# A change to a kernel

A Trainium2 kernel in raw Bass. Each change is traced through the code before it is run; then its result is given, and at the end why.

## The inputs

From the reference program:

~~~python
kernel_name = 'mk_gps_d1_gnn_r32_85af66'
~~~

The reference program's inputs, by name, type and shape:

~~~text
x: float32 [3125, 256]
src: int32 [50000]
dst: int32 [50000]
L0_gnn_W1: float32 [256, 128]
L0_gnn_b1: float32 [128]
L0_gnn_W2: float32 [128, 256]
L0_gnn_b2: float32 [256]
L0_mix_t: float32 [4]
L0_mix_w_qkv: float32 [256, 384]
L0_mix_mem_kv: float32 [2, 4, 32, 4]
L0_mix_w_out: float32 [128, 256]
L0_mix_b_out: float32 [256]
L0_mix_g_out: float32 [256]
L0_mix_g_pre: float32 [256]
L0_ffn_router_w: float32 [8, 256]
L0_ffn_w1: float32 [8, 256, 256]
L0_ffn_b1: float32 [8, 256]
L0_ffn_w2: float32 [8, 256, 256]
L0_ffn_b2: float32 [8, 256]
~~~

## The kernel

This version passes the check below. Parts that the changes do not touch are left out, as marked.

~~~python
from contextlib import ExitStack
import concourse.bass as bass
from concourse import mybir
ALU = mybir.AluOpType
ACT = mybir.ActivationFunctionType
AX = mybir.AxisListType
F32 = mybir.dt.float32
BF16 = mybir.dt.bfloat16
F16 = mybir.dt.float16
F32R = mybir.dt.float32r
I32 = mybir.dt.int32
P = 128
NODES, DIM, HID, EDGES = 3125, 256, 128, 50000
HEADS, HEAD_DIM, MEM = 4, 32, 4
EXPERTS = 8
W = 5
PT = 125
C = 5
SLOTS = C * W
WINDOWS = NODES // W
EDGE_TILES = -(-EDGES // P)
TCH = -(-EDGE_TILES // P)
TLAST = EDGE_TILES - (TCH - 1) * P
STEPS = 1024
CH = STEPS // P
KEYS = SLOTS * W
NO_NODE = 4000
NO_KEY = 1000.0
UNIT = 8
GROUP = 4
GROUPS = P // GROUP
QKV = 3 * HID
assert EDGE_TILES + WINDOWS - 1 <= STEPS and SLOTS * PT == NODES
class Steps:
    def __init__(self, eng, sem):
        self.eng, self.sem, self.n, self.base = eng, sem, 0, 0
    def did(self, ins):
        ins.then_inc(self.sem, 1)
        self.n += 1
    def wait(self):
        self.eng.wait_ge(self.sem, self.base + self.n)
    def enter(self, i, per):
        self.start, self.per, self.base = self.n, per, i * per
    def leave(self, count):
        assert self.n - self.start == self.per, (self.n - self.start, self.per)
        self.n, self.base = self.start + count * self.per, 0
def gps_layer(nc, x, src, dst, gnn_w1, gnn_b1, gnn_w2, gnn_b2, w_qkv, mem_kv, w_out, b_out, g_out,
              g_pre, router_w, moe_w1, moe_b1, moe_w2, moe_b2, out, dbg=None):
    ctx = ExitStack()
    with ctx:
        def sb(name, shape, dt, scope=ctx):
            return scope.enter_context(nc.sbuf_tensor(name, shape, dt))
        def sem(name):
            return ctx.enter_context(nc.semaphore(name))
        psA, psB, psC, psD = (ctx.enter_context(nc.psum_tensor(f"ps{n}", [P, 1024], F32)) for n in "ABCD")
        ident = sb("ident", [P, P], F32)
# ... lines 57 to 64 left out
        acc = sb("acc", [P, SLOTS, DIM], F32)
        hs = sb("hs", [P, SLOTS, HID], F32)
        dinv = sb("dinv", [P, SLOTS], F32)
        key = sb("key", [P, STEPS + P + 2 * UNIT], BF16)
        brow = sb("brow", [P, STEPS + P + 2 * UNIT], BF16)
        ones_row = sb("ones_row", [1, P], F32)
        hs_max = sb("hs_max", [P, 1], F32)
        top_hs = sb("top_hs", [1, 4], F32)
        scale = sb("scale", [P, 2], F32)
        sel = sb("sel", [P, CH, WINDOWS], F16)
        b1_all = sb("b1_all", [P, HID], F32)
        b2_all = sb("b2_all", [P, DIM], F32)
        w2g = sb("w2g", [P, DIM], F32)
        stats = sb("stats", [P, SLOTS, 6], F32)
        mv = sb("mv", [P, SLOTS, 2], F32)
        rstd = sb("rstd", [P, SLOTS], F32)
        small = sb("small", [P, 4, SLOTS], F32)
        wr = sb("wr", [P, 2, EXPERTS], F32)
        rw_nat = sb("rw_nat", [EXPERTS, DIM], F32)
        eb2 = sb("eb2", [EXPERTS, DIM], F32)
        eb1_nat = sb("eb1_nat", [2 * EXPERTS, P], F32)
        eb1 = sb("eb1", [P, 2 * EXPERTS], F32)
        comb = sb("comb", [P, SLOTS, EXPERTS], F32)
        with ExitStack() as st:
# ... lines 89 to 147 left out
                w_raw = sb("w_raw", [P, 2, EXPERTS, 2, DIM], F32, raw)
            w_lo = sb("w_lo", [P, 2, EXPERTS, 2, DIM], F32R, st)
            tok = sb("tok", [P, W, DIM], F32, st)
            tokT_hi = sb("tokT_hi", [P, 2, SLOTS * PT], F32R, st)
            tokT_lo = sb("tokT_lo", [P, 2, SLOTS * PT], F32R, st)
# ... lines 153 to 158 left out
            logit = sb("logit", [P, SLOTS, EXPERTS], F32, st)
# ... lines 160 to 163 left out
            combT = sb("combT", [EXPERTS, 2, 4 * PT], F32, st)
        pads = sem("pads")
        consts = sem("consts")
        in_edges = sem("in_edges")
        in_x = sem("in_x")
        in_w = sem("in_w")
        in_moe = sem("in_moe")
        v_ = sem("vector_steps")
        a_ = sem("scalar_steps")
        ident_ok = sem("ident_ok")
        q_ready = sem("q_ready")
        q_spread = sem("q_spread")
        q_used = sem("q_used")
# ... lines 177 to 213 left out
        tok_ok = sem("tok_ok")
        tok_added = sem("tok_added")
        tt_hi = sem("tt_hi")
        tt_lo = sem("tt_lo")
# ... lines 218 to 223 left out
        wr_ok = sem("wr_ok")
# ... lines 225 to 238 left out
        hs_ok = sem("hs_ok")
        hs_hi = sem("hs_hi")
        hs_lo = sem("hs_lo")
        max_ok = sem("max_ok")
        max_in = sem("max_in")
# ... lines 244 to 254 left out
        block = ctx.enter_context(nc.Block())
        TOKEN_PARTS = ((0, 0, W, psA[:, 0:W * P]), (1, 0, 3, psA[:, W * P:8 * P]), (1, 3, W, psC[:, 512:512 + 2 * P]))
# ... lines 257 to 259 left out
        def _(sp):
            full = (TCH - 1) * P
            n_last = EDGES // P - full
            tail = EDGES - (EDGES // P) * P
            sp.wait_ge(pads, 3)
            for e_sb, e in ((e_dst, dst), (e_src, src)):
                sp.dma_start(e_sb[:, 0:TCH - 1, :], e[0:full * P].rearrange("(c p e) -> p c e", p=P, e=P)).then_inc(in_edges, 16)
                sp.dma_start(e_sb[0:n_last, TCH - 1, :], e[full * P:(full + n_last) * P].rearrange("(p e) -> p e", e=P)).then_inc(in_edges, 16)
                sp.dma_start(e_sb[n_last:n_last + 1, TCH - 1, 0:tail], e[(full + n_last) * P:EDGES].rearrange("(p e) -> p e", p=1)).then_inc(in_edges, 16)
            ends = dst[0:(EDGES // P) * P].rearrange("(t e) -> t e", e=P)[:, P - 1:P]
            sp.dma_start(prev_dst[1:P, 0:1], ends[0:P - 1, :], allow_slow_non_contiguous=True).then_inc(in_edges, 16)
            for c in range(1, TCH):
                k = P if c < TCH - 1 else TLAST
                sp.dma_start(prev_dst[0:k, c:c + 1], ends[c * P - 1:c * P - 1 + k, :],
                             allow_slow_non_contiguous=True).then_inc(in_edges, 16)
            for lo, hi in ((0, 112), (112, PT)):
                sp.dma_start(acc_v[lo:hi], x_v[lo:hi]).then_inc(in_x, 16)
            loads = [
                (wcat[:, :, 0:HID], gnn_w1.rearrange("(k p) f -> p k f", p=P)),
# ... lines 279 to 291 left out
                (eb1_nat[:, :], moe_b1.rearrange("e (h p) -> (e h) p", p=P)),
            ]
            for to, frm in loads:
                sp.dma_start(to, frm).then_inc(in_w, 16)
            assert len(loads) == 15
            sp.wait_ge(summed, 2 * CH + 1)
            for i, w in enumerate((moe_w1, moe_w2)):
                sp.dma_start(w_raw[:, i, :, :, :].rearrange("p e k f -> p (e k) f"), w.rearrange("e (k p) f -> p (e k) f", p=P)).then_inc(in_moe, 16)
            out_v = out.rearrange("(c p m) f -> p c (m f)", p=PT, m=W)
            for c in range(C):
                group = min((W * c + W - 1) // 4, 6)
                sp.wait_ge(y_free, 2 + EXPERTS * (group + 1))
                for lo, hi in ((0, 112), (112, PT)):
                    sp.dma_start(out_v[lo:hi, c], acc_v[lo:hi, c]).then_inc(s_out, 16)
            sp.wait_ge(s_out, 32 * C)
            if dbg:
                for n, (wait, ap, to) in enumerate(dbg(locals_)):
                    if n == 0:
                        sp.wait_ge(*wait)
                    sp.dma_start(to, ap).then_inc(s_dbg, 16)
                sp.wait_ge(s_dbg, 16 * (n + 1))
        IN_W = 16 * 15
        IN_EDGES = 16 * 10
        @block.gpsimd
        def _(pool):
# ... lines 317 to 329 left out
            for i in range(2):
                pool.wait_ge(w_hi_ok, i + 1)
                pool.tensor_tensor(w_lo[:, i], w_raw[:, i], w_hi[:, i].bitcast(F32), ALU.subtract).then_inc(w_lo_ok, 1)
        CONSTS = 9
        @block.vector
        def _(v):
# ... lines 336 to 340 left out
            st.did(v.tensor_scalar(prev_w[:], prev_dst[:], 1.0 / W, -0.4, ALU.mult, ALU.add))
            v.tensor_scalar(ident[:], ident_row[:], ident_col[:], None, ALU.is_equal).then_inc(ident_ok, 1)
            st.wait()
            st.did(v.scalar_tensor_tensor(q_r[:], dst_w[:], -float(W), e_dst[:], ALU.mult, ALU.add))
# ... lines 345 to 358 left out
            st.wait()
            v.nop().then_inc(q_ready, 1)
            v.wait_ge(q_spread, 1)
            v.tensor_tensor(outside[:], psA[:], iota_s[:], ALU.not_equal).then_inc(q_used, 1)
# ... lines 363 to 397 left out
            for n in range(SLOTS):
                v.tensor_scalar(xn[0:PT, n, :], acc[0:PT, n, :], mv[0:PT, n, 0:1], rstd[0:PT, n:n + 1],
                                ALU.subtract, ALU.mult).then_inc(xn_ok, 1)
            v.wait_ge(in_w, IN_W)
            for k in range(2):
# ... lines 403 to 413 left out
            v.wait_ge(proj_q, SLOTS)
            v.tensor_reduce(kmax[0:PT, :], qkv[0:PT, :, HID:2 * HID].rearrange("p n f -> p f n"), AX.X, ALU.max).then_inc(mixdve, 1)
            v.tensor_reduce(kmax_col[:, 1:2], mem_k[:], AX.X, ALU.max).then_inc(mixdve, 1)
            v.wait_ge(mixpe, 1)
            st.did(v.tensor_reduce(kmax_col[:, 0:1], psA[:, 0:PT], AX.X, ALU.max))
# ... lines 419 to 421 left out
            st.wait()
            v.tensor_scalar(kmax_mat[:], ident[:], 0.0, kmax_col[:, 0:1], ALU.mult, ALU.add).then_inc(mixdve, 1)
            qv = qkv[0:PT, :, 0:HID].rearrange("p n (h d) -> p n h d", h=HEADS)
            qr = qred[0:PT, :].rearrange("p (n h) -> p n h", h=HEADS)
            qr_b = qr.unsqueeze(3).to_broadcast([PT, SLOTS, HEADS, HEAD_DIM])
            st.did(v.tensor_reduce(qr, qv, AX.X, ALU.max))
            st.wait()
            v.tensor_tensor(qv, qv, qr_b, ALU.subtract).then_inc(qs_ok, 1)
            v.wait_ge(mixpe, 2)
            kv_ = qkv[0:PT, :, HID:2 * HID]
            v.tensor_tensor(kv_, kv_, psA[0:PT, 256:256 + HID].unsqueeze(1).to_broadcast([PT, SLOTS, HID]),
                            ALU.subtract).then_inc(mixdve, 1)
            v.tensor_copy(memvT[:, 0:P], psB[0:MEM, 256:256 + P]).then_inc(mixdve, 1)
            st.did(v.tensor_copy(memkT[:], psB[0:MEM, 0:P]))
            st.wait()
            v.tensor_tensor(memkT[:], memkT[:], psA[0:MEM, 256:256 + HID], ALU.subtract).then_inc(mixdve, 1)
            v.memset(memvT[:, P:P + 1], 1.0).then_inc(mixdve, 1)
            v.memset(ctx_m[:], 0.0).then_inc(mixdve, 1)
# ... lines 440 to 452 left out
            for h in range(HEADS):
                s = slice(h * HEAD_DIM, (h + 1) * HEAD_DIM)
                v.tensor_scalar(ctx_m[s, s], ctx_sb[s, s], zinv[s, :], HEAD_DIM ** -0.5, ALU.mult, ALU.mult).then_inc(mixdve, 1)
            v.wait_ge(mixpe, 4)
            v.tensor_copy(ctxT[:], psB[:, 0:P]).then_inc(mixdve, 1)
            v.wait_ge(wr_in, 1)
            v.tensor_copy(wr[:], psD[:, 0:2 * EXPERTS].rearrange("p (k e) -> p k e", k=2)).then_inc(wr_ok, 1)
            v.tensor_copy(eb1[:], psD[:, 128:128 + 2 * EXPERTS]).then_inc(wr_ok, 1)
            v.wait_ge(mixpe, 5)
            v.tensor_copy(wmix[:], psB[:, 256:256 + DIM]).then_inc(mixdve, 1)
            for n in range(SLOTS):
                v.wait_ge(mo_in, n + 1)
                v.tensor_tensor(mix[0:PT, n, :], psC[0:PT, 512 * (n % 2):512 * (n % 2) + DIM], bout_all[0:PT, :], ALU.add).then_inc(mo_ok, 1)
            v.wait_ge(mss_ok, 1)
            st.did(v.tensor_scalar(small[0:PT, 3, :], small[0:PT, 3, :], 1e-12, 1.0 / DIM ** 0.5, ALU.max, ALU.mult))
# ... lines 468 to 475 left out
            st.wait()
            v.tensor_tensor(acc[0:PT], acc[0:PT], b2_all[0:PT, :].unsqueeze(1).to_broadcast([PT, SLOTS, DIM]), ALU.add).then_inc(mixdone, 1)
            def hot_unit(slot, column):
                cols = bass.ds(column, UNIT)
                for hot, n, val in ((hot_b, P, brow), (hot_k, KEYS, key)):
                    v.tensor_tensor(hot[:, slot], iota_j[:, 0:n, :].unsqueeze(1).to_broadcast([P, 2, n, GROUP]),
                                    val[:, cols].rearrange("p (g s) -> p g s", g=2).unsqueeze(2).to_broadcast([P, 2, n, GROUP]),
                                    ALU.is_equal).then_inc(hot_ready, 1)
            def make_scale(layer):
                st.did(v.tensor_reduce(hs_max[0:PT, :], hs[0:PT].rearrange("p n f -> p (n f)"), AX.X, ALU.max,
                                       apply_absolute_value=True))
                st.wait()
                v.nop().then_inc(max_ok, 1)
                v.wait_ge(max_in, layer + 1)
                st.did(v.tensor_reduce(top_hs[:, 0:1], psD[0:1, 768:768 + PT], AX.X, ALU.max))
                st.wait()
                st.did(v.tensor_scalar(top_hs[:, 0:1], top_hs[:, 0:1], 2.0 ** -90, None, ALU.max))
                st.wait()
                bits = top_hs[:, :].bitcast(I32)
                st.did(v.tensor_scalar(bits[:, 1:2], bits[:, 0:1], 0xFF << 23, None, ALU.bitwise_and))
                st.wait()
                st.did(v.tensor_scalar(bits[:, 2:3], bits[:, 1:2], -1.0, float((2 * 127 + 14) << 23), ALU.mult, ALU.add))
                st.did(v.tensor_scalar(bits[:, 3:4], bits[:, 1:2], float((14 - 7) << 23), None, ALU.subtract))
                st.wait()
                v.nop().then_inc(pow_ok, 1)
                v.wait_ge(pow_in, layer + 1)
                st.did(v.tensor_copy(scale[:, :], psD[:, 896:898]))
                st.wait()
                v.nop().then_inc(scale_ok, 1)
            def hs_low(c, n):
                v.wait_ge(hs_hi, n + 1)
                v.scalar_tensor_tensor(hs2[0:PT, bass.ds(W * c, W), 1, :], hs[0:PT, bass.ds(W * c, W), :], scale[0:PT, 0:1],
                                       hs2[0:PT, bass.ds(W * c, W), 0, :], ALU.mult, ALU.subtract).then_inc(hs_lo, 1)
            v.nop().then_inc(sums_free, 2)
            v.nop().then_inc(merge_used, 1)
            v.nop().then_inc(hs_ok, 1)
            v.nop().then_inc(g2_ok, 2)
            v.wait_ge(mixdone, 1)
            v.wait_ge(proj_h, SLOTS)
            st.wait()
            def hot_units(count, chunk, first, g):
                with v.Fori(0, count) as i:
                    for u in range(2):
                        v.wait_ge(built, 4 * i + 2 * (first + u + 1) + g)
                        hot_unit(u, 2 * UNIT * i + P * chunk + UNIT * (first + u))
            hot_units(9, 0, 0, 0)
            make_scale(0)
            with v.Fori(0, C) as c:
                hs_low(c, c)
            for layer in range(2):
                k0, g0 = CH * layer, GROUPS * (1 + CH * layer)
                def two_chunks(kp, last):
                    for par in range(2):
                        if not (last and par):
                            hot_units(7 if last else 8, 2 * kp + par + 1, 2, 2 * GROUPS * kp + (g0 + GROUPS * par))
                        v.wait_ge(hi_ok, 2 * kp + (k0 + par + 1))
                        hi_p, lo_p = (part2[:, part, bass.ds(2 * kp + par, 1), :].rearrange("p a f -> p (a f)") for part in range(2))
                        v.scalar_tensor_tensor(lo_p, (psB, psC)[par][:, 0:W * HID], 1.0 / P, hi_p, ALU.mult, ALU.subtract).then_inc(sums_free, 1)
                with v.Fori(0, CH // 2 - layer) as kp:
                    two_chunks(kp, False)
                if layer:
                    two_chunks(CH // 2 - 1, True)
                def post_of(c):
                    dv = dinv[0:PT, bass.ds(W * c, W)].unsqueeze(2).to_broadcast([PT, W, HID])
                    v.wait_ge(merged, c + (C * layer + 1))
                    v.scalar_tensor_tensor(post_v, psD[0:PT, 0:W * HID].rearrange("p (d f) -> p d f", d=W), scale[0:PT, 1:2],
                                           hs[0:PT, bass.ds(W * c, W), :], ALU.mult, ALU.add).then_inc(merge_used, 1)
                    v.wait_ge(merge_used, c + (C * layer + 2))
                    return dv
                post_v = post[0:PT, :].rearrange("p (d f) -> p d f", d=W)
                if layer == 0:
                    with v.Fori(0, C) as c:
                        st.enter(c, 2)
                        v.wait_ge(hs_ok, c + 1)
                        dv = post_of(c)
                        st.did(v.tensor_tensor(post_v, post_v, dv, ALU.mult))
                        st.wait()
                        st.did(v.tensor_tensor(post_v, post_v, b1_all[0:PT, :].unsqueeze(1).to_broadcast([PT, W, HID]), ALU.add))
                        st.wait()
                        v.scalar_tensor_tensor(hs[0:PT, bass.ds(W * c, W), :], post_v, 0.0, dv, ALU.max, ALU.mult).then_inc(hs_ok, 1)
                        st.leave(C)
                    v.wait_ge(hs_ok, C + 1)
                    make_scale(1)
                    with v.Fori(0, C) as c:
                        hs_low(c, c + C)
            def token_low(c):
                v.wait_ge(tt_hi, 3 * c + 3)
                for k, d0, d1, ps in TOKEN_PARTS:
                    cols = bass.ds(W * PT * c + PT * d0, PT * (d1 - d0))
                    v.tensor_tensor(tokT_lo[:, k, cols].rearrange("p (d q) -> p d q", q=PT), ps.rearrange("p (d q) -> p d q", q=P)[:, :, 0:PT],
                                    tokT_hi[:, k, cols].bitcast(F32).rearrange("p (d q) -> p d q", q=PT), ALU.subtract).then_inc(tt_lo, 1)
            def block(c, before):
                if before is not None:
                    v.wait_ge(at_in, c + 1)
                    v.wait_ge(tok_ok, c)
                dv = post_of(c)
                v.tensor_tensor(post_v, post_v, dv, ALU.mult).then_inc(post_ok, 1)
                a = acc[0:PT, bass.ds(W * c, W), :]
                if before is not None:
                    b = acc[0:PT, bass.ds(W * before, W), :]
                    v.tensor_tensor(b, b, tok[0:PT], ALU.add).then_inc(tok_added, 1)
                v.wait_ge(g2_in, c + 2)
                v.tensor_tensor(a[:, 0:4, :], psB[0:PT, :].rearrange("p (d f) -> p d f", d=4), a[:, 0:4, :], ALU.add).then_inc(g2_ok, 1)
                v.tensor_tensor(a[:, 4:5, :], psC[0:PT, 0:DIM].rearrange("p (d f) -> p d f", d=1), a[:, 4:5, :], ALU.add).then_inc(g2_ok, 1)
                v.wait_ge(g2_ok, 2 * c + 4)
                for d in range(W):
                    st.did(v.bn_stats(stats[0:PT, d, :], a[:, d, :]))
                st.wait()
                for d in range(W):
                    st.did(v.bn_aggr(mv[0:PT, d, :], stats[0:PT, d, :]))
                st.wait()
                v.tensor_scalar(small[0:PT, 2, 0:W], mv[0:PT, 0:W, 1], 1e-5, None, ALU.add).then_inc(var_ok, 1)
                if before is not None:
                    token_low(before)
                v.wait_ge(std_ok, c + 2)
                st.did(v.reciprocal(rstd[0:PT, 0:W], small[0:PT, 3, 0:W]))
                st.wait()
                if before is not None:
                    v.wait_ge(tok_added, c)
                for d in range(W):
                    ins = v.tensor_scalar(tok[0:PT, d, :], a[:, d, :], mv[0:PT, d, 0:1], rstd[0:PT, d:d + 1], ALU.subtract, ALU.mult)
                    if d < W - 1:
                        st.did(ins)
                ins.then_inc(tok_ok, 1)
            layer = 1
            v.nop().then_inc(tt_lo, 6)
            block(0, None)
            with v.Fori(0, C - 1) as i:
                st.enter(i, 3 * W)
                block(i + 1, i)
                st.leave(C - 1)
            v.wait_ge(tok_ok, C)
            st.did(v.tensor_tensor(acc[0:PT, W * (C - 1):SLOTS, :], acc[0:PT, W * (C - 1):SLOTS, :], tok[0:PT], ALU.add))
            token_low(C - 1)
            v.wait_ge(logit_in, 1)
            st.did(v.tensor_copy(logit[0:PT], psD[0:PT, 512:512 + SLOTS * EXPERTS].rearrange("p (n e) -> p n e", e=EXPERTS)))
            st.wait()
            for n in range(SLOTS):
                st.did(v.max(top[0:PT, n, :], logit[0:PT, n, :]))
            st.wait()
            for n in range(SLOTS):
                st.did(v.max_index(topi[0:PT, n, :], top[0:PT, n, :], logit[0:PT, n, :]))
            v.tensor_tensor(prob[0:PT], logit[0:PT], top[0:PT, :, 0:1].to_broadcast([PT, SLOTS, EXPERTS]), ALU.subtract).then_inc(lg_ok, 1)
            st.wait()
            for j in range(2):
# ... lines 621 to 640 left out
            def add_bias2(g, n0, tiles):
                v.wait_ge(eb_in, g + 1)
                a = acc[0:PT, bass.ds(n0, tiles), :]
                v.tensor_tensor(a, a, (psC, psD)[g % 2][0:PT, 0:DIM * tiles].rearrange("p (t f) -> p t f", f=DIM), ALU.add).then_inc(eb_ok, 1)
            st.wait()
            for g in range(7):
                add_bias2(g, 4 * g, 4 if g < 6 else 1)
            v.wait_ge(eb_ok, 7)
            def take(base, n0, tiles, f):
                v.wait_ge(down, base + (f + 3))
                v.wait_ge(y_free, base + (f + 2))
                for t in range(tiles):
                    a = acc[0:PT, bass.ds(n0 + t, 1), :].rearrange("p a f -> p (a f)")
                    cw = comb[0:PT, bass.ds(n0 + t, 1), f:f + 1].rearrange("p a e -> p (a e)")
                    y = v.scalar_tensor_tensor(a, (psC, psD)[f % 2][0:PT, DIM * t:DIM * t + DIM], cw, a, ALU.mult, ALU.add)
                y.then_inc(y_free, 1)
            def expert_group(base, n0, tiles, size):
                for e in range(EXPERTS + 1):
                    if e < EXPERTS:
                        v.wait_ge(down, base + (e + 1))
                        for h in range(2):
                            v.wait_ge(h_hi_ok, 2 * base + (2 * e + h + 1))
                            v.tensor_tensor(h_lo[:, e % 2, h, 0:size], g_sb[:, e % 2, h, 0:size], h_hi[:, e % 2, h, 0:size].bitcast(F32),
                                            ALU.subtract).then_inc(h_lo_ok, 1)
                    if e:
                        take(base, n0, tiles, e - 1)
            v.nop().then_inc(y_free, 2)
            v.nop().then_inc(h_lo_ok, 4)
            with v.Fori(0, 6) as g:
                expert_group(EXPERTS * g, 4 * g, 4, 4 * PT)
            expert_group(6 * EXPERTS, 24, 1, PT + 1)
        @block.tensor
        def _(pe):
# ... lines 674 to 701 left out
            def transposes(n):
                pe.wait_ge(xn_ok, n + 1)
                if n >= 2:
                    pe.wait_ge(xt_ok, n - 1)
                for k in range(2):
                    m = pe.transpose(psB[:, 512 * (n % 2) + P * k:512 * (n % 2) + P * k + PT], xn[0:PT, n, P * k:P * k + P], ident[0:PT, 0:PT])
                m.then_inc(xt_in, 1)
            def project(n):
                if n == 0:
                    pe.wait_ge(wcat_ok, 2)
                pe.wait_ge(xt_ok, n + 1)
                if n >= 2:
                    pe.wait_ge(proj_h, n - 1)
                    pe.wait_ge(proj_q, n - 1)
                for k in range(2):
                    m = pe.matmul(psC[0:PT, 512 * (n % 2):512 * (n % 2) + 512], xnT[:, n % 2, k, :], wcat[:, k, :], start=(k == 0), stop=(k == 1))
                m.then_inc(proj, 1)
# ... lines 719 to 736 left out
            pe.wait_ge(mixdve, 13)
            pe.transpose(psB[:, 0:P], ctx_m[:], ident[:, :]).then_inc(mixpe, 1)
            pe.wait_ge(mixdve, 14)
            pe.matmul(psB[:, 256:256 + DIM], ctxT[:], wout[:], start=True, stop=True).then_inc(mixpe, 1)
            pe.wait_ge(qs_ok, 2)
            def q_transpose(n):
                if n >= 2:
                    pe.wait_ge(qt_ok, n - 1)
                pe.transpose(psD[:, 512 * (n % 2):512 * (n % 2) + PT], qkv[0:PT, n, 0:HID], ident[0:PT, 0:PT]).then_inc(qt_in, 1)
            for k in range(2):
                pe.transpose(psD[:, EXPERTS * k:EXPERTS * k + EXPERTS], rw_nat[:, P * k:P * k + P], ident[0:EXPERTS, 0:EXPERTS])
            pe.transpose(psD[:, 128:128 + 2 * EXPERTS], eb1_nat[:], ident[0:2 * EXPERTS, 0:2 * EXPERTS]).then_inc(wr_in, 1)
            pe.wait_ge(mixpe, 5)
            pe.wait_ge(mixdve, 15)
            pe.wait_ge(wr_ok, 2)
            q_transpose(0)
            for n in range(SLOTS):
# ... lines 754 to 756 left out
                if n >= 2:
                    pe.wait_ge(mo_ok, n - 1)
                pe.matmul(psC[0:PT, 512 * (n % 2):512 * (n % 2) + DIM], qT[:, n % 2, :], wmix[:], start=True, stop=True).then_inc(mo_in, 1)
            def build(g, j, slot):
                if j % 2 == 0:
                    pe.wait_ge(hot_ready, g + 2)
                bank = 512 * (j % 2)
                for q in range(GROUP):
                    m = pe.matmul(psA[:, bank + KEYS * q:bank + KEYS * q + KEYS], hot_b[:, slot, j % 2, :, q], hot_k[:, slot, j % 2, :, q],
                                  start=True, stop=True)
                m.then_inc(built, 1)
            def add_slot(par, a, start):
                ca = counts5[0:PT, par, a, :, :]
                ha = hs2[0:PT, a, :, :]
                for d in range(W):
                    for part in range(2):
                        m = pe.matmul((psB, psC)[par][:, HID * d:HID * d + HID], ca[:, d, :], ha[:, part, :],
                                      start=start and part == 0 and d % 4 == 0, stop=part == 1, skip_group_check=True)
                return m
            def merge(c, used):
                pe.wait_ge(merge_used, used)
                for lo, hi in ((0, 512), (512, W * HID)):
                    for k in range(CH):
                        for part in range(2):
                            m = pe.matmul(psD[0:PT, lo:hi], sel[:, k, bass.ds(PT * c, PT)], part2[:, part, k, lo:hi],
                                          start=(k == 0 and part == 0), stop=(k == CH - 1 and part == 1))
                m.then_inc(merged, 1)
            pe.nop().then_inc(built, 4)
            pe.nop().then_inc(down, 2)
            pe.wait_ge(consts, 9)
            pe.nop().then_inc(at_in, 1)
            pe.nop().then_inc(g2_in, 1)
            pe.nop().then_inc(summed, 1)
            pe.wait_ge(mo_ok, SLOTS)
            with pe.Fori(0, 8) as i:
                for j in range(4):
                    pe.wait_ge(counts_ok, 4 * i + j + 1)
                    build(4 * i + j, j, j // 2)
            for layer in range(2):
                k0, g0 = CH * layer, GROUPS * (1 + CH * layer)
                pe.wait_ge(max_ok, layer + 1)
                pe.transpose(psD[0:1, 768:768 + PT], hs_max[0:PT, :], ident[0:PT, 0:PT]).then_inc(max_in, 1)
                pe.wait_ge(pow_ok, layer + 1)
                pe.matmul(psD[:, 896:898], ones_row[:, :], top_hs[:, 2:4], start=True, stop=True).then_inc(pow_in, 1)
                pe.wait_ge(hs_lo, C * (layer + 1))
                def two_chunks(kp, last):
                    for par in range(2):
                        pe.wait_ge(counts_ok, 2 * GROUPS * kp + (g0 + GROUPS * par + 2))
                        pe.wait_ge(sums_free, 2 * kp + (k0 + par + 1))
                        add_slot(par, 0, True)
                        due = 1
                        for j in range(0 if last and par else GROUPS):
                            g = 2 * GROUPS * kp + (g0 + GROUPS * par + j)
                            pe.wait_ge(counts_ok, g + 1)
                            build(g, j, j // 2 % 2)
                            while GROUPS * due < (SLOTS - 2) * (j + 1):
                                add_slot(par, due, False)
                                due += 1
                        for a in range(due, SLOTS):
                            m = add_slot(par, a, False)
                        m.then_inc(summed, 1)
                with pe.Fori(0, CH // 2 - layer) as kp:
                    two_chunks(kp, False)
# ... lines 820 to 822 left out
                if layer == 0:
                    with pe.Fori(0, C) as c:
                        merge(c, c + 1)
            def post_transposes(c):
                pe.wait_ge(post_ok, c + 1)
                pe.wait_ge(tt_lo, 3 * c + 3)
                for d in range(W):
                    m = pe.transpose(psA[:, P * d:P * d + PT], post[0:PT, HID * d:HID * d + HID], ident[0:PT, 0:PT])
                m.then_inc(at_in, 1)
            def times_w2(c):
                pe.wait_ge(at_ok, c + 1)
                pe.wait_ge(g2_ok, 2 * c + 2)
                for d in range(W):
                    o = psB[0:PT, DIM * d:DIM * d + DIM] if d < 4 else psC[0:PT, 0:DIM]
                    m = pe.matmul(o, aggT[:, d, 0:PT], w2g[:], start=True, stop=True)
                m.then_inc(g2_in, 1)
            def token_transposes(c):
                pe.wait_ge(tok_ok, c + 1)
                pe.wait_ge(tt_lo, 3 * c + 6)
                for j in range(2 * W):
                    o = psA[:, P * j:P * j + PT] if j < 8 else psC[:, 512 + P * (j - 8):512 + P * (j - 8) + PT]
                    m = pe.transpose(o, tok[0:PT, j % W, P * (j // W):P * (j // W) + P], ident[0:PT, 0:PT])
                m.then_inc(tt_in, 1)
            def logits(c):
                pe.wait_ge(tt_lo, 3 * c + 9)
                for n in range(W * c, W * c + W):
                    for k in range(2):
                        for part in range(2):
                            m = pe.matmul(psD[0:PT, 512 + EXPERTS * n:512 + EXPERTS * n + EXPERTS],
                                          (tokT_hi, tokT_lo)[part][:, k, PT * n:PT * n + PT].bitcast(F32), wr[:, k, :],
                                          start=(k == 0 and part == 0), stop=(k == 1 and part == 1))
                return m
            merge(0, C + 1)
            merge(1, C + 2)
            post_transposes(0)
            times_w2(0)
            with pe.Fori(0, C - 2) as i:
                merge(i + 2, i + (C + 3))
                post_transposes(i + 1)
                times_w2(i + 1)
                token_transposes(i)
            post_transposes(C - 1)
            times_w2(C - 1)
            token_transposes(C - 2)
            for c in range(C - 1):
                logits(c)
            token_transposes(C - 1)
            logits(C - 1).then_inc(logit_in, 1)
            def comb_transposes(g, tiles):
                if g == 0:
                    pe.wait_ge(comb_ok, 1)
                if g >= 2:
                    pe.wait_ge(ct_ok, g - 1)
                for t in range(tiles):
                    m = pe.transpose(psA[0:EXPERTS, 512 * (g % 2) + PT * t:512 * (g % 2) + PT * t + PT], comb[0:PT, 4 * g + t, :], ident[0:PT, 0:PT])
                m.then_inc(ct_in, 1)
            def bias2(g, tiles):
                pe.wait_ge(ct_ok, g + 1)
                if g >= 2:
                    pe.wait_ge(eb_ok, g - 1)
                for t in range(tiles):
                    m = pe.matmul((psC, psD)[g % 2][0:PT, DIM * t:DIM * t + DIM], combT[:, g % 2, PT * t:PT * t + PT], eb2[:], start=True, stop=True)
                m.then_inc(eb_in, 1)
            comb_transposes(0, 4)
            for g in range(7):
                if g < 6:
                    comb_transposes(g + 1, 4 if g < 5 else 1)
                bias2(g, 4 if g < 6 else 1)
            THREE = ((0, 0), (0, 1), (1, 0))
            def up(E, cols, size, e):
                pe.wait_ge(g_ok, 2 * E + 2)
                for h in range(2):
                    for i, (a, b) in enumerate(THREE):
                        for k in range(2):
                            m = pe.matmul((psA, psB)[e % 2][:, 512 * h:512 * h + size], (w_hi, w_lo)[a][:, 0, e, k, P * h:P * h + P],
                                          (tokT_hi, tokT_lo)[b][:, k, bass.ds(cols, size)], start=(i == 0 and k == 0), stop=(i == 2 and k == 1))
                    m.then_inc(upped, 1)
# ... lines 900 to 920 left out
        def _(act):
# ... lines 922 to 949 left out
            for n in range(SLOTS):
                act.wait_ge(qt_in, n + 1)
                if n >= 2:
                    act.wait_ge(mo_in, n - 1)
                act.copy(qT[:, n % 2, :], psD[:, 512 * (n % 2):512 * (n % 2) + PT]).then_inc(qt_ok, 1)
                if n >= 1:
                    act.wait_ge(mo_ok, n)
# ... lines 957 to 963 left out
            act.activation(small[0:PT, 3, :], small[0:PT, 2, :], ACT.Sqrt).then_inc(mss_ok, 1)
            act.nop().then_inc(counts_ok, 2)
            act.nop().then_inc(g_ok, 4)
            act.preload_act_table(ACT.Copy)
            def take_counts(g, par, j, col):
                act.wait_ge(built, g + 5)
                act.copy(counts[:, par, :, bass.ds(col, GROUP)].rearrange("p j s -> p s j"),
                         psA[:, 512 * (j % 2):512 * (j % 2) + GROUP * KEYS].rearrange("p (s j) -> p s j", s=GROUP)).then_inc(counts_ok, 1)
            def hs_high(layer):
                act.wait_ge(scale_ok, layer + 1)
                with act.Fori(0, C) as c:
                    act.activation(hs2[0:PT, bass.ds(W * c, W), 0, :], hs[0:PT, bass.ds(W * c, W), :], ACT.Copy, scale=scale[0:PT, 0:1]).then_inc(hs_hi, 1)
            with act.Fori(0, 8) as i:
                for j in range(4):
                    take_counts(4 * i + j, 0, j, 4 * GROUP * i + GROUP * j)
            hs_high(0)
            for layer in range(2):
# ... lines 981 to 983 left out
                def two_chunks(kp, last):
                    for par in range(2):
                        if not (last and par):
                            act.wait_ge(summed, 2 * kp + (k0 + par + 1))
                            with act.Fori(0, 8) as i:
                                for j in range(4):
                                    take_counts(2 * GROUPS * kp + 4 * i + (g0 + GROUPS * par + j), 1 - par, j, 4 * GROUP * i + GROUP * j)
                        act.wait_ge(summed, 2 * kp + (k0 + par + 2))
                        act.activation(part2[:, 0, bass.ds(2 * kp + par, 1), :].rearrange("p a f -> p (a f)"), (psB, psC)[par][:, 0:W * HID],
                                       ACT.Copy, scale=1.0 / P).then_inc(hi_ok, 1)
# ... lines 994 to 997 left out
                if layer == 0:
                    hs_high(1)
            def agg_copy(c):
                act.wait_ge(at_in, c + 2)
                act.wait_ge(g2_in, c + 1)
                act.copy(aggT[:, :, 0:PT], psA[:, 0:W * P].rearrange("p (d q) -> p d q", d=W)[:, :, 0:PT]).then_inc(at_ok, 1)
            def std(c):
                act.wait_ge(var_ok, c + 2)
                act.activation(small[0:PT, 3, 0:W], small[0:PT, 2, 0:W], ACT.Sqrt).then_inc(std_ok, 1)
            def token_high(c):
                act.wait_ge(tt_in, c + 1)
                for k, d0, d1, ps in TOKEN_PARTS:
                    act.copy(tokT_hi[:, k, bass.ds(W * PT * c + PT * d0, PT * (d1 - d0))].rearrange("p (d q) -> p d q", q=PT),
                             ps.rearrange("p (d q) -> p d q", q=P)[:, :, 0:PT]).then_inc(tt_hi, 1)
            def weights_high(i):
                act.wait_ge(in_moe, 32)
                act.copy(w_hi[:, i], w_raw[:, i]).then_inc(w_hi_ok, 1)
            agg_copy(0)
            std(0)
            weights_high(0)
            with act.Fori(0, C - 1) as i:
                agg_copy(i + 1)
                token_high(i)
                std(i + 1)
            token_high(C - 1)
            weights_high(1)
            act.wait_ge(lg_ok, 1)
            act.activation(prob[0:PT], prob[0:PT], ACT.Exp).then_inc(ex_ok, 1)
            for g in range(7):
                size = PT * (4 if g < 6 else 1)
# ... lines 1028 to 1031 left out
            act.preload_act_table(ACT.Gelu)
            act.wait_ge(wr_ok, 2)
            def hidden(base, size):
                for e in range(EXPERTS):
                    act.wait_ge(down, base + (e + 1))
                    for h in range(2):
                        E = 2 * base + (2 * e + h + 1)
                        act.wait_ge(upped, E)
                        act.wait_ge(h_lo_ok, E)
                        act.activation(g_sb[:, e % 2, h, 0:size], (psA, psB)[e % 2][:, 512 * h:512 * h + size], ACT.Gelu,
                                       bias=eb1[:, 2 * e + h:2 * e + h + 1]).then_inc(g_ok, 1)
                    for h in range(2):
                        act.wait_ge(g_ok, 2 * base + (2 * e + h + 5))
                        act.copy(h_hi[:, e % 2, h, 0:size], g_sb[:, e % 2, h, 0:size]).then_inc(h_hi_ok, 1)
# ... lines 1046 to 1048 left out
_INS = ['x', 'src', 'dst', 'L0_gnn_W1', 'L0_gnn_b1', 'L0_gnn_W2', 'L0_gnn_b2', 'L0_mix_w_qkv', 'L0_mix_mem_kv', 'L0_mix_w_out',
        'L0_mix_b_out', 'L0_mix_g_out', 'L0_mix_g_pre', 'L0_ffn_router_w', 'L0_ffn_w1', 'L0_ffn_b1', 'L0_ffn_w2', 'L0_ffn_b2']
_OUTS = [((NODES, DIM), 'float32')]
def kernel(**inputs):
# ... lines 1053 to 1058 left out
    for name in _INS:
        a = _np.ascontiguousarray(inputs[name])
        arrays[f"in_{name}_dram"] = a
        args.append(nc.dram_tensor(f"in_{name}_dram", a.shape, _mybir.dt.from_np(a.dtype), kind="ExternalInput").ap())
    for i, (shape, dtype) in enumerate(_OUTS):
        dt = _mybir.dt.from_np(_np.dtype(dtype))
        args.append(nc.dram_tensor(f"out_{i}_dram", shape, dt, kind="ExternalOutput").ap())
# ... lines 1066 to 1070 left out
~~~

## The check

Each version is built for the chip and then run in the instruction-level simulator with its race detector on. The run must end, and the outputs must be finite and agree with the reference within bounds. A version can fail by a data race, a semaphore race, a deadlock, NaN or inf, wrong values, a read of memory that it has not written, or a refusal by the build. The simulator fills memory that was never written with NaN and refuses most reads of bytes that still belong to an earlier tile.

## Change 1, to the kernel above

~~~diff
--- before.py
+++ after.py
@@ -68,7 +68,7 @@
         key = sb("key", [P, STEPS + P + 2 * UNIT], BF16)
         brow = sb("brow", [P, STEPS + P + 2 * UNIT], BF16)
         ones_row = sb("ones_row", [1, P], F32)
-        hs_max = sb("hs_max", [P, 1], F32)
+        hs_max = sb("hs_max", [P, C + 1], F32)
         top_hs = sb("top_hs", [1, 4], F32)
         scale = sb("scale", [P, 2], F32)
         sel = sb("sel", [P, CH, WINDOWS], F16)
@@ -79,7 +79,8 @@
         mv = sb("mv", [P, SLOTS, 2], F32)
         rstd = sb("rstd", [P, SLOTS], F32)
         small = sb("small", [P, 4, SLOTS], F32)
-        wr = sb("wr", [P, 2, EXPERTS], F32)
+        wr_hi = sb("wr_hi", [P, 2, EXPERTS], F32R)
+        wr_lo = sb("wr_lo", [P, 2, EXPERTS], F32R)
         rw_nat = sb("rw_nat", [EXPERTS, DIM], F32)
         eb2 = sb("eb2", [EXPERTS, DIM], F32)
         eb1_nat = sb("eb1_nat", [2 * EXPERTS, P], F32)
@@ -456,7 +457,10 @@
             v.wait_ge(mixpe, 4)
             v.tensor_copy(ctxT[:], psB[:, 0:P]).then_inc(mixdve, 1)
             v.wait_ge(wr_in, 1)
-            v.tensor_copy(wr[:], psD[:, 0:2 * EXPERTS].rearrange("p (k e) -> p k e", k=2)).then_inc(wr_ok, 1)
+            wr_ps = psD[:, 0:2 * EXPERTS].rearrange("p (k e) -> p k e", k=2)
+            st.did(v.tensor_copy(wr_hi[:], wr_ps))
+            st.wait()
+            v.tensor_tensor(wr_lo[:], wr_ps, wr_hi[:].bitcast(F32), ALU.subtract).then_inc(wr_ok, 1)
             v.tensor_copy(eb1[:], psD[:, 128:128 + 2 * EXPERTS]).then_inc(wr_ok, 1)
             v.wait_ge(mixpe, 5)
             v.tensor_copy(wmix[:], psB[:, 256:256 + DIM]).then_inc(mixdve, 1)
@@ -482,8 +486,7 @@
                                     val[:, cols].rearrange("p (g s) -> p g s", g=2).unsqueeze(2).to_broadcast([P, 2, n, GROUP]),
                                     ALU.is_equal).then_inc(hot_ready, 1)
             def make_scale(layer):
-                st.did(v.tensor_reduce(hs_max[0:PT, :], hs[0:PT].rearrange("p n f -> p (n f)"), AX.X, ALU.max,
-                                       apply_absolute_value=True))
+                st.did(v.tensor_reduce(hs_max[0:PT, 0:1], hs_max[0:PT, 1:C + 1], AX.X, ALU.max))
                 st.wait()
                 v.nop().then_inc(max_ok, 1)
                 v.wait_ge(max_in, layer + 1)
@@ -519,6 +522,9 @@
                         v.wait_ge(built, 4 * i + 2 * (first + u + 1) + g)
                         hot_unit(u, 2 * UNIT * i + P * chunk + UNIT * (first + u))
             hot_units(9, 0, 0, 0)
+            st.did(v.tensor_reduce(hs_max[0:PT, 1:C + 1], hs[0:PT].rearrange("p (c d) f -> p c (d f)", d=W), AX.X, ALU.max,
+                                   apply_absolute_value=True))
+            st.wait()
             make_scale(0)
             with v.Fori(0, C) as c:
                 hs_low(c, c)
@@ -545,7 +551,7 @@
                 post_v = post[0:PT, :].rearrange("p (d f) -> p d f", d=W)
                 if layer == 0:
                     with v.Fori(0, C) as c:
-                        st.enter(c, 2)
+                        st.enter(c, 3)
                         v.wait_ge(hs_ok, c + 1)
                         dv = post_of(c)
                         st.did(v.tensor_tensor(post_v, post_v, dv, ALU.mult))
@@ -553,8 +559,11 @@
                         st.did(v.tensor_tensor(post_v, post_v, b1_all[0:PT, :].unsqueeze(1).to_broadcast([PT, W, HID]), ALU.add))
                         st.wait()
                         v.scalar_tensor_tensor(hs[0:PT, bass.ds(W * c, W), :], post_v, 0.0, dv, ALU.max, ALU.mult).then_inc(hs_ok, 1)
+                        v.wait_ge(hs_ok, c + 2)
+                        st.did(v.tensor_reduce(hs_max[0:PT, bass.ds(c + 1, 1)], hs[0:PT, bass.ds(W * c, W), :].rearrange("p d f -> p (d f)"),
+                                               AX.X, ALU.max))
                         st.leave(C)
-                    v.wait_ge(hs_ok, C + 1)
+                    st.wait()
                     make_scale(1)
                     with v.Fori(0, C) as c:
                         hs_low(c, c + C)
@@ -564,16 +573,16 @@
                     cols = bass.ds(W * PT * c + PT * d0, PT * (d1 - d0))
                     v.tensor_tensor(tokT_lo[:, k, cols].rearrange("p (d q) -> p d q", q=PT), ps.rearrange("p (d q) -> p d q", q=P)[:, :, 0:PT],
                                     tokT_hi[:, k, cols].bitcast(F32).rearrange("p (d q) -> p d q", q=PT), ALU.subtract).then_inc(tt_lo, 1)
-            def block(c, before):
-                if before is not None:
+            def post2(c):
+                if c:
                     v.wait_ge(at_in, c + 1)
-                    v.wait_ge(tok_ok, c)
                 dv = post_of(c)
                 v.tensor_tensor(post_v, post_v, dv, ALU.mult).then_inc(post_ok, 1)
-                a = acc[0:PT, bass.ds(W * c, W), :]
-                if before is not None:
-                    b = acc[0:PT, bass.ds(W * before, W), :]
-                    v.tensor_tensor(b, b, tok[0:PT], ALU.add).then_inc(tok_added, 1)
+            layer = 1
+            v.nop().then_inc(tt_lo, 6)
+            post2(0)
+            for c in range(C):
+                a = acc[0:PT, W * c:W * c + W, :]
                 v.wait_ge(g2_in, c + 2)
                 v.tensor_tensor(a[:, 0:4, :], psB[0:PT, :].rearrange("p (d f) -> p d f", d=4), a[:, 0:4, :], ALU.add).then_inc(g2_ok, 1)
                 v.tensor_tensor(a[:, 4:5, :], psC[0:PT, 0:DIM].rearrange("p (d f) -> p d f", d=1), a[:, 4:5, :], ALU.add).then_inc(g2_ok, 1)
@@ -585,30 +594,28 @@
                     st.did(v.bn_aggr(mv[0:PT, d, :], stats[0:PT, d, :]))
                 st.wait()
                 v.tensor_scalar(small[0:PT, 2, 0:W], mv[0:PT, 0:W, 1], 1e-5, None, ALU.add).then_inc(var_ok, 1)
-                if before is not None:
-                    token_low(before)
+                if c < C - 1:
+                    post2(c + 1)
+                if c:
+                    v.wait_ge(tok_ok, c)
+                    b = acc[0:PT, W * (c - 1):W * c, :]
+                    v.tensor_tensor(b, b, tok[0:PT], ALU.add).then_inc(tok_added, 1)
+                    token_low(c - 1)
                 v.wait_ge(std_ok, c + 2)
                 st.did(v.reciprocal(rstd[0:PT, 0:W], small[0:PT, 3, 0:W]))
                 st.wait()
-                if before is not None:
+                if c:
                     v.wait_ge(tok_added, c)
                 for d in range(W):
                     ins = v.tensor_scalar(tok[0:PT, d, :], a[:, d, :], mv[0:PT, d, 0:1], rstd[0:PT, d:d + 1], ALU.subtract, ALU.mult)
                     if d < W - 1:
                         st.did(ins)
                 ins.then_inc(tok_ok, 1)
-            layer = 1
-            v.nop().then_inc(tt_lo, 6)
-            block(0, None)
-            with v.Fori(0, C - 1) as i:
-                st.enter(i, 3 * W)
-                block(i + 1, i)
-                st.leave(C - 1)
             v.wait_ge(tok_ok, C)
             st.did(v.tensor_tensor(acc[0:PT, W * (C - 1):SLOTS, :], acc[0:PT, W * (C - 1):SLOTS, :], tok[0:PT], ALU.add))
             token_low(C - 1)
             v.wait_ge(logit_in, 1)
-            st.did(v.tensor_copy(logit[0:PT], psD[0:PT, 512:512 + SLOTS * EXPERTS].rearrange("p (n e) -> p n e", e=EXPERTS)))
+            st.did(v.tensor_copy(logit[0:PT], psC[0:PT, 768:768 + SLOTS * EXPERTS].rearrange("p (n e) -> p n e", e=EXPERTS)))
             st.wait()
             for n in range(SLOTS):
                 st.did(v.max(top[0:PT, n, :], logit[0:PT, n, :]))
@@ -795,14 +802,14 @@
             for layer in range(2):
                 k0, g0 = CH * layer, GROUPS * (1 + CH * layer)
                 pe.wait_ge(max_ok, layer + 1)
-                pe.transpose(psD[0:1, 768:768 + PT], hs_max[0:PT, :], ident[0:PT, 0:PT]).then_inc(max_in, 1)
+                pe.transpose(psD[0:1, 768:768 + PT], hs_max[0:PT, 0:1], ident[0:PT, 0:PT]).then_inc(max_in, 1)
                 pe.wait_ge(pow_ok, layer + 1)
                 pe.matmul(psD[:, 896:898], ones_row[:, :], top_hs[:, 2:4], start=True, stop=True).then_inc(pow_in, 1)
-                pe.wait_ge(hs_lo, C * (layer + 1))
                 def two_chunks(kp, last):
                     for par in range(2):
                         pe.wait_ge(counts_ok, 2 * GROUPS * kp + (g0 + GROUPS * par + 2))
                         pe.wait_ge(sums_free, 2 * kp + (k0 + par + 1))
+                        pe.wait_ge(hs_lo, C * layer + 1)
                         add_slot(par, 0, True)
                         due = 1
                         for j in range(0 if last and par else GROUPS):
@@ -810,6 +817,8 @@
                             pe.wait_ge(counts_ok, g + 1)
                             build(g, j, j // 2 % 2)
                             while GROUPS * due < (SLOTS - 2) * (j + 1):
+                                if due % W == 0:
+                                    pe.wait_ge(hs_lo, C * layer + due // W + 1)
                                 add_slot(par, due, False)
                                 due += 1
                         for a in range(due, SLOTS):
@@ -843,29 +852,27 @@
                     o = psA[:, P * j:P * j + PT] if j < 8 else psC[:, 512 + P * (j - 8):512 + P * (j - 8) + PT]
                     m = pe.transpose(o, tok[0:PT, j % W, P * (j // W):P * (j // W) + P], ident[0:PT, 0:PT])
                 m.then_inc(tt_in, 1)
+            THREE = ((0, 0), (0, 1), (1, 0))
             def logits(c):
                 pe.wait_ge(tt_lo, 3 * c + 9)
-                for n in range(W * c, W * c + W):
-                    for k in range(2):
-                        for part in range(2):
-                            m = pe.matmul(psD[0:PT, 512 + EXPERTS * n:512 + EXPERTS * n + EXPERTS],
-                                          (tokT_hi, tokT_lo)[part][:, k, PT * n:PT * n + PT].bitcast(F32), wr[:, k, :],
-                                          start=(k == 0 and part == 0), stop=(k == 1 and part == 1))
+                for d in range(W):
+                    out_cols = psC[0:PT, bass.ds(768 + EXPERTS * W * c + EXPERTS * d, EXPERTS)]
+                    for i, (a, b) in enumerate(THREE):
+                        for k in range(2):
+                            m = pe.matmul(out_cols, (tokT_hi, tokT_lo)[a][:, k, W * PT * c + PT * d:W * PT * c + PT * d + PT],
+                                          (wr_hi, wr_lo)[b][:, k, :], start=(i == 0 and k == 0), stop=(i == 2 and k == 1))
                 return m
             merge(0, C + 1)
-            merge(1, C + 2)
-            post_transposes(0)
-            times_w2(0)
-            with pe.Fori(0, C - 2) as i:
-                merge(i + 2, i + (C + 3))
-                post_transposes(i + 1)
-                times_w2(i + 1)
-                token_transposes(i)
-            post_transposes(C - 1)
-            times_w2(C - 1)
-            token_transposes(C - 2)
-            for c in range(C - 1):
-                logits(c)
+            for c in range(C):
+                post_transposes(c)
+                times_w2(c)
+                if c < C - 1:
+                    merge(c + 1, C + c + 2)
+                if c >= 1:
+                    token_transposes(c - 1)
+                if c >= 2:
+                    logits(c - 2)
+            logits(C - 2)
             token_transposes(C - 1)
             logits(C - 1).then_inc(logit_in, 1)
             def comb_transposes(g, tiles):
@@ -888,7 +895,6 @@
                 if g < 6:
                     comb_transposes(g + 1, 4 if g < 5 else 1)
                 bias2(g, 4 if g < 6 else 1)
-            THREE = ((0, 0), (0, 1), (1, 0))
             def up(E, cols, size, e):
                 pe.wait_ge(g_ok, 2 * E + 2)
                 for h in range(2):
@@ -1010,15 +1016,15 @@
                     act.copy(tokT_hi[:, k, bass.ds(W * PT * c + PT * d0, PT * (d1 - d0))].rearrange("p (d q) -> p d q", q=PT),
                              ps.rearrange("p (d q) -> p d q", q=P)[:, :, 0:PT]).then_inc(tt_hi, 1)
             def weights_high(i):
-                act.wait_ge(in_moe, 32)
+                act.wait_ge(in_moe, 16 * (i + 1))
                 act.copy(w_hi[:, i], w_raw[:, i]).then_inc(w_hi_ok, 1)
-            agg_copy(0)
-            std(0)
-            weights_high(0)
-            with act.Fori(0, C - 1) as i:
-                agg_copy(i + 1)
-                token_high(i)
-                std(i + 1)
+            for c in range(C):
+                agg_copy(c)
+                std(c)
+                if c == 1:
+                    weights_high(0)
+                if c:
+                    token_high(c - 1)
             token_high(C - 1)
             weights_high(1)
             act.wait_ge(lg_ok, 1)
~~~

### Trace

1. The hunks in order.
   - `hs_max` grows to `[P, C + 1]`.
   - `wr` becomes `wr_hi` and `wr_lo`, both F32R, filled from psD columns 0:16 (`wr_ok`).
   - `make_scale` reduces `hs_max` columns 1:6 into column 0. A reduce over `hs` precedes `make_scale(0)`, and one reduce per trip joins the layer-0 loop (`st` per trip 2 to 3).
   - The final `hs_ok` wait becomes `st.wait()`.
   - `block` becomes `post2` plus an unrolled loop, and the `tok_ok` wait moves later.
   - The logits move from psD 512: to psC 768:968.
   - PE reads `hs_max[0:PT, 0:1]`, and its `hs_lo` waits are split per window group.
   - PE's tail order changes: `logits(c - 2)` follows `token_transposes(c - 1)`.
   - `THREE` moves up.
   - `weights_high` waits for `16 * (i + 1)` on `in_moe`.
   - ACT's tail is unrolled.

2. Are `wr_hi` and `wr_lo` written before use? `st.did(v.tensor_copy(wr_hi[:], wr_ps))`, then `st.wait()`, then the subtract with `.then_inc(wr_ok, 1)`, then the `eb1` copy brings `wr_ok` to 2. PE waits `wr_ok` 2 before reusing psD, so the second read of `wr_ps` is safe. The subtract has one PSUM input and one SBUF input. The three products drop only lo times lo, as in `up`. The logit operands are F32R on both sides. This closes.

3. Is every `hs_max` column written? Before `make_scale(0)`, a reduce over `"p (c d) f -> p c (d f)"` gives 5 columns, which is 1:6, and `st.wait()` follows. In the loop, trips c=0, 2, 4 write columns 1, 3, 5, each after `v.wait_ge(hs_ok, c + 2)`. `hs_ok` starts at 1, so trip 4 waits for 6 = C + 1, which covers the removed wait. The three `st.did` calls match `st.enter(c, 3)`. The values are non-negative after the max with 0 times `dv`, so dropping the absolute value is harmless. The transpose reads column 0 after `max_ok`.

4. Can `add_slot` read `hs2` too early? Layer 0 waits `hs_lo` 1 for slots 0 to 4. The `while` admits `due` while 32·due < 23·(j+1), so up to 22, and it waits at 5, 10, 15, 20 for 2, 3, 4, 5. The remaining slots 23 and 24 belong to group 5, already waited for. Layer 1 waits for 6 to 10 in its first chunk. The last odd chunk skips the waits for 7 to 10, but earlier chunks have met them. Closed. Vector's `hs_low` loop needs only ACT's `hs_high`, so no cycle arises.

5. Does the new tail deadlock?
   - c=0: `post2(0)` raises `post_ok` to 1. PE transposes (`tt_lo` 3 ≤ 6), ACT copies (`at_in` 2), and `times_w2(0)` gives `g2_in` 2. `merge(1, C + 2)` needs `merge_used` 7, given by `post2(0)`. `post2(1)` needs `merged` 7, which comes next.
   - c=2: `post_transposes(2)` needs `tt_lo` 9 from `token_low(0)` at vector trip 1. `token_transposes(1)` needs `tok_ok` 2. `post2(3)` needs `merge(3)`, which needs `post2(2)`.
   - c=4: `post_transposes(4)` needs `tt_lo` 15 from `token_low(2)` at vector trip 3. `logits(3)` needs 18, and `logits(4)` needs 21 from the final `token_low`.
   No cycle is found.

6. The `tok_ok` wait now stands after `bn_aggr`. Can trip c overwrite `mv[:, 4]` while trip c-1's last `tok` instruction reads it? Between them vector waits on `g2_ok` 2c+4 and on the `st` count of `bn_stats`, both raised by later vector instructions. The Trainium skill states that the Vector queue is strict FIFO and that the next operation starts only after the pipe drains, with exceptions for unheld neighbours. Those waits on later completions sit in between, so this hazard is weak. `tok` itself is still protected by `tok_added` and by `token_low`.

7. Do the logits share a PSUM bank with a live reader? `psC[..., 768 + ...]` lies in psC's second bank, columns 512:1024. `TOKEN_PARTS` puts its third part at psC 512:768, the same bank and the same partitions. At PE c=2, `token_transposes(1)` raises `tt_in` to 2. Then `logits(0)` waits only `tt_lo` 9, which `token_transposes(1)` already required. ACT's `token_high(1)` waits `tt_in` 2 and copies psC 512:768, so that read and PE's 30 matmuls into 768:808 have no order between them. The bytes are disjoint, but the PSUM page of the Trainium skill says that a PE write against a ScalarE read in one bank and quadrant collides even at disjoint columns. In the old order, logits went to psD, away from the token bank. Vector's `token_low(1)` read is exposed in the same way. This is a possible fault, subject to timing.

8. What meets `act.wait_ge(in_moe, 16 * (i + 1))` at i=0? SP issues two loads back to back, for `moe_w1` and `moe_w2`, each `.then_inc(in_moe, 16)`, with no wait between them. Both add to one semaphore. The DMA page says that each engine posts its own +1 and that completion is not FIFO per issuing engine. It names this very case: two DMAs in flight sharing a semaphore can pass the first's threshold on mixed increments. So 16 can be reached with, for example, 9 from the first load and 7 from the second. ACT would then copy `w_raw[:, 0]` with part of it not landed. The old wait, 32, was the total of both and admitted only one meaning. Other visible waits over several DMAs, `IN_W` = 240 and `s_out` at `32 * C`, are totals too.

9. Does something else order the first load before `weights_high(0)`? The loads start after `summed` reaches `2 * CH + 1`, and ACT's preceding `agg_copy(1)` and `std(1)` depend on PE and vector, not on `in_moe`. Nothing printed separates the two loads' increments. In practice both may long be done by then, but the threshold is still ambiguous. `weights_high(1)` waits for 32 and is sound.

10. Weighing: the arithmetic, the counts and the new tile writers hold. Two faults remain. The `in_moe` wait of 16 with two unordered increments is present on every schedule as a property of the program, and ACT meets it at c=1. The psC bank overlap first appears at c=2 and depends on overlap in time. The forecast is a semaphore race on `in_moe`, with the bank conflict second. A pass would require the checker to take the two loads on one queue as ordered and the bank overlap to be tolerated.

Verdict before the run: it fails with a semaphore race (chance of passing: 27 in 100).

### Result

The version failed with a semaphore race.

~~~text
SemaphoreRace: Activation (I-6982) waits for semaphore $105 in_moe >= 16, which can be met by SP (I-81) (incremented it to 16) and also by SP (I-82) (incremented it to 32): on hardware the wait may pass after either.
~~~

## Trying a fix

Step 8 found this fault: Activation (I-6982) is `weights_high(0)`, and its 16 on `in_moe` may come from SP's I-81, I-82 or a mix. A repair needs an unambiguous threshold; the total, 32, supplies it in the faulty line without delaying either load.

~~~diff
--- before.py
+++ after.py
@@ -1017,5 +1017,5 @@
                              ps.rearrange("p (d q) -> p d q", q=P)[:, :, 0:PT]).then_inc(tt_hi, 1)
             def weights_high(i):
-                act.wait_ge(in_moe, 16 * (i + 1))
+                act.wait_ge(in_moe, 32)
                 act.copy(w_hi[:, i], w_raw[:, i]).then_inc(w_hi_ok, 1)
             for c in range(C):
~~~

Two loads add 16 each, so 32 is reached only when both have landed, and no later printed increment exists. SP issues both after `summed` reaches 17, without needing the ACT tail, so no cycle is added. The risks left are the psC bank shared by `logits` and the token copies, and the moved `tok_ok` wait before `mv` is rewritten. The first has disjoint bytes and the second has later vector completions between, so a pass is likelier than not. Chance of passing: 72 in 100.

The patched version failed with a data race.

~~~text
PsumBankConflict: PSUM bank conflict (core 0): Activation READ(psC) and the earlier PE WRITE(psC) both use PSUM bank 5, partitions 0-31, and nothing orders them: the earlier instruction is PE instruction #6739 and engine Activation is only synchronized with PE instructions through #6719. Two engines may not access one 2048-byte PSUM bank within the same 32-partition quadrant at the same time, reads included and whether or not their bytes overlap (here partitions 0-124 on PE and 0-127 on Activation): the bank is one single-ported RAM per partition and the hardware does not arbitrate. On trn2 the NEFF runs to completion and NRT reports TRAINIUM_NC_ERROR_TYPE_PSUM_COLLISION (NRT_EXEC_COMPLETED_WITH_ERR, code 1004), a colliding read can return corrupted data and a colliding Activation or DVE write is mostly dropped; measured for every pairing of a PE write, an Activation read or write and a DVE read or write in one block, clean across quadrants and across banks. Order the two with a semaphore wait, or put them on different banks. (neuron-cc's scheduler fences such pairs, in a pass concou
~~~

### A second try, on top of the first

The first fault is gone; the bank conflict of step 7, which it hid, now shows. The cut message names PE write #6739 and an Activation read in bank 5, with Activation synchronized with PE only through #6719. Bank 5 is psC 512:1024. The change put the logits at psC 768:968 and issues `logits(c - 2)` after `token_transposes(c - 1)`, whose `tt_in` releases `token_high(c - 1)` and then `token_low(c - 1)` to read psC 512:768. The logits wait for `tt_lo` 3c + 3, which covers only `token_low(c - 2)`. A repair must put the logits where no token read is open. Before `token_transposes(c - 1)`, that same wait closes the older reads, and `tt_in` orders the logits before the next ones. `logits(C - 2)` and `logits(C - 1)` already wait for 18 and 21, so they are safe.

~~~diff
--- before.py
+++ after.py
@@ -869,8 +869,8 @@
                 if c < C - 1:
                     merge(c + 1, C + c + 2)
+                if c >= 2:
+                    logits(c - 2)
                 if c >= 1:
                     token_transposes(c - 1)
-                if c >= 2:
-                    logits(c - 2)
             logits(C - 2)
             token_transposes(C - 1)
~~~

`token_transposes(c - 1)` waits for the same `tt_lo` 3c + 3, so the swap adds no new dependency and no cycle, and every count stays. Each logits group closes before the transposes enter the bank; they may clear its written bits but leave the finished logits as data. The other printed bank users are held by `g2_ok`, `at_ok`, `merge_used` and `tt_lo`. What could still fail is the moved `tok_ok` wait or a tolerance on the split logits. Chance of passing: 82 in 100.

The patched version passed the check.

The run confirms that the two patches together pass the check; the patched version was not run on a chip. The swap cures the bank conflict and keeps the unrolled tail with its logits in psC. It adds no wait, but it does add an order, so "no new dependency" holds for the waits only: `tt_in` now rises after `logits(c - 2)`, and the token reads of psC wait for it. The 32 cures the wait on `in_moe` but gives up the chance to copy `moe_w1` while `moe_w2` is still loading. A semaphore for each load, at SP's loop and in `weights_high`, would keep it. No run tested the swap alone.

## Why change 1 failed

The DMA page of the Trainium skill gives the rule for `in_moe`: a DMA's 16 increments come from engines that finish independently, and two DMAs in flight on one semaphore can fill a count before the first has landed. The old threshold, 32, was the total of both loads and could not be met before both had landed.

The second rule is on the PSUM page: two engines need an order between them for each bank and quadrant, not for each byte. Before the change the logits went to psD, away from the token reads in psC, and were issued only after the loop over merges and transposes.

By those pages a chip could be harmed twice, if the accesses overlap in time. `act.copy(w_hi[:, i], w_raw[:, i])` could read parts of `w_raw[:, 0]` that have not landed, and the token copies could read wrong values from psC, with `PSUM_COLLISION` raised. Not run on a chip.

The trace in hindsight. Step 8 decided the first result, with the right pair and threshold, and step 7 found the fault that the second run reported.

Step 2 holds: the wait for `wr_ok` 2 precedes `q_transpose(0)`, which is the next write of psD 0:16, and `wr_ok` reaches 2 only after the subtract and the `eb1` copy.

Step 4 holds: at j = 31 the bound is 32·due < 23·32 = 736, so `due` = 22 is the last slot that the `while` adds, and 23 and 24 remain.

Step 7: "into 768:808" fits `logits(0)`, 5 × 8 = 40 columns. Its "possible fault, subject to timing" was too mild for this check, which asks for an order whatever the timing.

Step 6 leaves its hazard "weak"; the patched version keeps that order and passed.

To carry over. When a wait on a semaphore shared by several DMAs is lowered from their total to a partial count, check whether a later DMA already in flight can supply part of that count. When a PSUM result moves to another bank, check the order against every other engine that uses that bank in the same 32-partition quadrants, even at other columns.
